# A change to a kernel

A Trainium2 kernel in Tile for eight cores. Each change is traced through the code before it is run; then its result is given, and at the end why.

## The inputs

From the reference program:

~~~python
kernel_name = 'mk_macaron_d1_jaxref_r8_d0baf5'
~~~

The reference program's inputs, by name, type and shape, before any split over the cores:

~~~text
L0_attn_x: bfloat16 [4, 1024, 128]
L0_attn_w_q12: bfloat16 [128, 256]
L0_attn_w_k12: bfloat16 [128, 256]
L0_attn_w_v: bfloat16 [128, 128]
L0_attn_lambda_q1: bfloat16 [128]
L0_attn_lambda_k1: bfloat16 [128]
L0_attn_lambda_q2: bfloat16 [128]
L0_attn_lambda_k2: bfloat16 [128]
L0_ffn_Wr: bfloat16 [8, 128]
L0_ffn_br: bfloat16 [8]
L0_ffn_W1: bfloat16 [8, 512, 128]
L0_ffn_b1: bfloat16 [8, 512]
L0_ffn_W2: bfloat16 [8, 128, 512]
L0_ffn_b2: bfloat16 [8, 128]
L0_ffn_gamma: bfloat16 [128]
L0_ffn_beta: bfloat16 [128]
~~~

## The kernel

This version passes the check below.

~~~python
from concourse import bass, mybir
from concourse.masks import make_identity
BF = mybir.dt.bfloat16
F32 = mybir.dt.float32
ALU = mybir.AluOpType
ACT = mybir.ActivationFunctionType
AX = mybir.AxisListType
EPS = 1e-5
D = 128
E = 8
COLD, SECOND, AHEAD = 4.98, 0.0, 0.12
SCALE = 128.0 ** -0.25
SAFE = (72.0 / 128.0) ** 4
def input_shard_spec():
    return {
        "L0_attn_x": (("core_a", "core_b"), "hbm", None),
        "L0_ffn_W1": (("core_a", "core_b", "hbm"), None, None),
        "L0_ffn_W2": (("core_a", "core_b", "hbm"), None, None),
        "L0_ffn_b1": (("core_a", "core_b", "hbm"), None),
    }
def ca(n, ptr=0):
    return 0.052 + n / 1200.0 + 0.095 * ptr
def cv(n, ptr=0):
    return (62 + n) / 960.0 + 0.065 * ptr
def cm(n):
    return n / 1950.0
class Bank:
    def __init__(self, kind):
        self.kind, self.ops, self.slot, self.left = kind, [], None, 0
    @property
    def t(self):
        return self.slot.tile
class Slot:
    def __init__(self, tile):
        self.tile, self.free = tile, 0.0
class Node:
    def __init__(self, opts, deps, banks, lat, bias, at):
        self.opts, self.banks, self.lat, self.bias, self.at = opts, banks, lat, bias, at
        self.deps = [d for d in deps if d is not None]
        self.succ, self.need, self.end, self.eng, self.level = [], 0, None, None, 0.0
class Graph:
    def __init__(self):
        self.nodes = []
        self.bias = 0.0
        self.arm = 0
    def op(self, opts, deps=(), banks=(), lat=None, bias=0.0, at=0.0):
        if isinstance(opts, tuple):
            opts = [opts]
        n = Node(opts, list(deps), [b for b in banks if b is not None], lat, bias + self.bias, at)
        n.arm = self.arm
        for d in n.deps:
            d.succ.append(n)
        for b in n.banks:
            b.ops.append(n)
        self.nodes.append(n)
        return n
    @staticmethod
    def gap(a, b_eng):
        if a.lat is not None:
            return a.lat
        if a.eng == "T":
            return 0.03 if b_eng == "T" else 0.2
        return 0.13
    def plan(self, slots, arm=1, prefix=()):
        nodes = [n for n in self.nodes if n.arm in (0, arm)]
        for n in reversed(nodes):
            n.level = min(o[1] for o in n.opts) + max([s.level + 0.15 for s in n.succ if s.arm in (0, arm)], default=0.0)
        for n in nodes:
            n.need, n.end = len(n.deps), None
            for b in n.banks:
                b.left, b.slot = len(b.ops), None
        for k in slots:
            for s in slots[k]:
                s.free = 0.0
        free, order, forced = {}, [], list(prefix)[::-1]
        ready = [n for n in nodes if n.need == 0]
        while ready:
            cand = []
            given = forced.pop() if forced else None
            for n in ready if given is None else [given[0]]:
                t0 = n.at
                for d in n.deps:
                    t0 = max(t0, d.end)
                want = [b for b in n.banks if b.slot is None]
                if want:
                    fs = sorted(s.free for s in slots[want[0].kind] if s.free is not None)
                    if len(fs) < len(want):
                        continue
                    t0 = max(t0, fs[len(want) - 1] + 0.15)
                best = None
                for i, (eng, cost, fn) in enumerate(n.opts):
                    if given is not None and i != given[1]:
                        continue
                    st = max([t0, free.get(eng, 0.0)] + [d.end + self.gap(d, eng) for d in n.deps])
                    if eng == "T" and st < COLD:
                        cost *= 1.63
                    if best is None or st + cost + SECOND * i < best[4]:
                        best = (st, st + cost, eng, fn, st + cost + SECOND * i, i)
                cand.append((best, n))
            if not cand:
                return None, 1e9
            first, eng = min((c[0][0], c[0][2]) for c in cand)
            (st, en, eng, fn, _, i), n = max((c for c in cand if c[0][2] == eng and c[0][0] <= first + AHEAD), key=lambda c: c[1].level + c[1].bias)
            for b in n.banks:
                if b.slot is None:
                    b.slot = min((s for s in slots[b.kind] if s.free is not None), key=lambda s: s.free)
                    b.slot.free = None
            if eng == "T":
                now = max(free.get("T", 0.0), 1.7)
                idle = [s for k in slots for s in slots[k] if s.free is not None and s.free + 0.3 < now]
                if idle:
                    k = (st - now - 0.03) / 0.107 if now < COLD else (st - now - 0.06) / 0.066 if now < 8.4 else 0.6 * (st - now - 0.1) / 0.066
                    if k >= 1:
                        order.append((int(k), min(idle, key=lambda s: s.free).tile, st, None, 0))
            order.append((0, fn, st, n, i))
            free[eng], n.end, n.eng = en, en, eng
            for b in n.banks:
                b.left -= 1
                if b.left == 0:
                    b.slot.free = max(o.end for o in b.ops)
            ready.remove(n)
            for s in n.succ:
                if s.arm in (0, arm):
                    s.need -= 1
                    if s.need == 0:
                        ready.append(s)
        assert all(n.end is not None for n in nodes)
        return order, max(n.end for n in nodes)
    def places(self, arm):
        return {b: b.slot for n in self.nodes if n.arm in (0, arm) for b in n.banks}
def kernel(tc, ins, outs):
    nc = tc.nc
    ins = {k: v[tuple(slice(None) for _ in v.shape)] for k, v in ins.items()}
    outr = outs[0][:, :, :].rearrange("b s d -> (b s) d").rearrange("(r p j) d -> p r j d", p=128, j=4)
    V, S, P, T = nc.vector, nc.scalar, nc.gpsimd, nc.tensor
    S.preload_act_table_set("natural_log_exp_and_others")
    pid = V.partition_id()
    partner = V.snap((pid + 1) % 2 + (pid // 2) * 2)
    groups = [list(range(8))]
    G = Graph()
    op = G.op
    with tc.sbuf_pool(name="c", bufs=1) as cp, tc.psum_pool(name="ps", bufs=1) as pp:
        slots = {}
        for kind, n in (("b", 4), ("o", 2), ("s", 2)):
            slots[kind] = [Slot(pp.tile([128, 512], F32, name="ps%s%d" % (kind, i))) for i in range(n)]
        cnt = [0]
        made, again = [], []
        def buf(shape, dt=F32, name="t"):
            if again:
                return again.pop()
            cnt[0] += 1
            made.append(None)
            made[-1] = cp.tile(shape, dt, name="%s_%d" % (name, cnt[0]))
            return made[-1]
        recvb = [buf([128, 8, w], BF, "recv") for w in (256, 128, 128)]
        fin = [buf([128, 8, w], BF, "fin") for w in (256, 128, 128)]
        w1t = [buf([128, E, w], BF, "w1t") for w in (128, 128, 256)]
        w2t = buf([128, E, 512], BF, "w2t")
        with tc.collective(replica_groups=groups, shared_outs=[t[:] for t in w1t + [w2t] + recvb + fin], sems=10) as cc, tc.manual_schedule():
            loaded = {}
            def load(eng, tile, src, key, at):
                eng.dma_start(out=tile, in_=src)
                loaded[key] = op(("L" + key, 0.0, None), at=at, lat=0.0)
            w1n = buf([128, 4, D], BF, "w1n")
            load(nc.sync, w1n[:], ins["L0_ffn_W1"][0].rearrange("(p c) d -> p c d", c=4), "w1", 2.35)
            xb = buf([128, 4, D], BF, "xb")
            load(nc.scalar, xb[:], ins["L0_attn_x"][0].rearrange("(p j) d -> p j d", j=4), "x", 2.85)
            b1o = buf([128, 4], BF, "b1o")
            load(nc.sync, b1o[:], ins["L0_ffn_b1"][0].rearrange("(p c) -> p c", c=4), "b1", 2.95)
            w2n = buf([128, 512], BF, "w2n")
            load(nc.scalar, w2n[:], ins["L0_ffn_W2"][0], "w2", 4.3)
            wrn = buf([8, D], BF, "wrn")
            load(nc.sync, wrn[:], ins["L0_ffn_Wr"], "wr", 3.5)
            brb = buf([128, 8], BF, "brb")
            load(nc.sync, brb[:], ins["L0_ffn_br"].unsqueeze(0).to_broadcast([128, 8]), "br", 3.8)
            b2n = buf([8, D], BF, "b2n")
            load(nc.sync, b2n[:], ins["L0_ffn_b2"], "b2", 4.2)
            wqk = buf([128, 512], BF, "wqk")
            load(nc.sync, wqk[:, 0:256], ins["L0_attn_w_q12"], "wq", 4.7)
            load(nc.sync, wqk[:, 256:512], ins["L0_attn_w_k12"], "wk", 5.1)
            gb = buf([128, 2, D], BF, "gb")
            load(nc.sync, gb[:, 0], ins["L0_ffn_gamma"].unsqueeze(0).to_broadcast([128, D]), "ga", 5.5)
            load(nc.sync, gb[:, 1], ins["L0_ffn_beta"].unsqueeze(0).to_broadcast([128, D]), "be", 5.9)
            wv = buf([128, 128], BF, "wv")
            load(nc.sync, wv[:], ins["L0_attn_w_v"], "wv", 6.3)
            lamv = buf([1, 4, D], BF, "lamv")
            for i, nm in enumerate(["q1", "k1", "q2", "k2"]):
                load(nc.sync, lamv[:, i], ins["L0_attn_lambda_" + nm].unsqueeze(0), nm, 14.0)
            epsb = buf([128, 1], F32, "epsb")
            V.memset(epsb[:], EPS)
            warm = buf([128, 264], BF, "warm")
            V.memset(warm[:], 0.0)
            probe = buf([1, 9], F32, "probe")
            V.memset(probe[:], 0.0)
            V.tensor_copy(out=probe[:, 8:9], in_=probe[:, bass.ds(partner, 1)])
            idb = buf([128, 128], BF, "idb")
            make_identity(nc, idb[:])
            idf = buf([128, 128], F32, "idf")
            P.tensor_copy(out=idf[:], in_=idb[:])
            onesf = buf([1, 128], F32, "onesf")
            P.memset(onesf[:], 1.0)
            start = op(("L0", 0.0, None), at=1.95)
            def evict(out, src, n, deps, bank, add=None):
                if add is None:
                    o = [("A", ca(n), lambda: S.copy(out=out, in_=src())), ("V", cv(n), lambda: V.tensor_copy(out=out, in_=src()))]
                else:
                    o = [("A", ca(n), lambda: S.activation(out=out, in_=src(), func=ACT.Identity, bias=add)), ("V", cv(n), lambda: V.tensor_scalar_add(out, src(), add))]
                return op(o, deps, [bank])
            self_order, xfer_order = [], []
            def bcast(out, src, sem, nbytes, deps, first=0.0):
                def go():
                    cc.remote_dma_broadcast_einops(out, src, remote_sem=cc.sems[sem], repeat="R p f -> S p R f")
                    cc.wait_inc(cc.sems[sem], 16, acquire=[out])
                tr = op(("P", 0.06 + first, go), list(deps) + self_order, lat=0.42)
                self_order[:] = [tr]
                xfer = op(("X", 1.46 * nbytes / 65536.0, None), [tr] + xfer_order, lat=0.5)
                xfer_order[:] = [xfer]
                return xfer
            def rstd(src, scale, n, deps, mul=0.0):
                ln, rs = buf([128, n], F32, "ln"), buf([128, n], F32, "rs")
                a = op(("A", 0.19, lambda: S.activation(out=ln[:], in_=src, func=ACT.Ln, bias=epsb[:], scale=scale)), deps)
                return rs, op(("A", 0.1, lambda: S.activation(out=rs[:], in_=ln[:], func=ACT.Exp, bias=mul, scale=-0.5)), [a])
            def stats(src, deps):
                st, mv = buf([128, len(deps), 6], F32, "st"), buf([128, len(deps), 2], F32, "mv")
                ag = []
                for j in range(len(deps)):
                    a = op(("V", 0.205, lambda j=j: V.bn_stats(out=st[:, j], in_=src[:, j])), [deps[j]])
                    ag.append(op(("V", 0.08, lambda j=j: V.bn_aggr(out=mv[:, j], in_=st[:, j])), [a]))
                rs, n = rstd(mv[:, :, 1], 1.0, len(deps), ag)
                return mv, rs, n, ag
            def stats1(src, dep, bias=0.0):
                st, mv = buf([128, 6], F32, "st"), buf([128, 2], F32, "mv")
                a = op(("V", 0.205, lambda: V.bn_stats(out=st[:], in_=src)), [dep], bias=bias)
                ag = op(("V", 0.08, lambda: V.bn_aggr(out=mv[:], in_=st[:])), [a], bias=bias)
                rs, n = rstd(mv[:, 1:2], 1.0, 1, [ag])
                n.bias += bias
                return mv, rs, n, ag
            def norm(dst, src, deps):
                mv, rs, n, ag = stats(src, deps)
                return [op([("V", cv(128, 1), lambda j=j: V.tensor_scalar(dst[:, j], src[:, j], mv[:, j, 0:1], rs[:, j:j + 1], ALU.subtract, ALU.mult)),
                            ("P", 0.5, lambda j=j: P.tensor_scalar(dst[:, j], src[:, j], mv[:, j, 0:1], rs[:, j:j + 1], ALU.subtract, ALU.mult))], [n, ag[j]]) for j in range(len(deps))]
            def own_expert():
                rs, b1s, be = buf([128, 4]), buf([128, 4]), buf([128, 4])
                nb = op(("V", 0.07, lambda: V.tensor_scalar_mul(b1s[:], b1o[:], 1.0 / D)), [loaded["b1"]], bias=60)
                res = []
                for g, (k0, m) in enumerate(((0, 1), (1, 1), (2, 2))):
                    sl = slice(k0, k0 + m)
                    wc, w1o = buf([128, m, D], BF), buf([128, 128 * m], BF)
                    a = op(("V", 0.06 + 0.135 * m, lambda sl=sl: V.reduce_sum(out=rs[:, sl], in_=w1n[:, sl], axis=AX.X)), [loaded["w1"]], bias=60)
                    b = op(("V", 0.08, lambda sl=sl: V.scalar_tensor_tensor(out=be[:, sl], in0=rs[:, sl], scalar=-1.0 / D, in1=b1s[:, sl], op0=ALU.mult, op1=ALU.add)), [a, nb], bias=60)
                    cs = []
                    for c in range(m):
                        k = k0 + c
                        cs.append(op([("V", 0.17, lambda c=c, k=k, wc=wc: V.tensor_scalar(wc[:, c], w1n[:, k], be[:, k:k + 1], None, ALU.add)),
                                      ("A", 0.3, lambda c=c, k=k, wc=wc: S.activation(out=wc[:, c], in_=w1n[:, k], func=ACT.Identity, bias=be[:, k:k + 1]))], [b], bias=60))
                    bk = Bank("b")
                    def tp(bk=bk, wc=wc, m=m):
                        for c in range(m):
                            T.matmul(bk.t[:, c * 128:(c + 1) * 128], lhsT=wc[:, c], rhs=idb[:], start=True, stop=True)
                    t = op(("T", 0.11 * m, tp), cs + [start], [bk], bias=60)
                    ev = evict(w1o[:], lambda bk=bk, m=m: bk.t[:, :128 * m], 128 * m, [t], bk)
                    ev.bias = 60
                    res.append(bcast(w1t[g][:], w1o[:], (0, 6, 9)[g], 32768 * m, [ev]))
                w2o, bk = buf([128, 512], BF), Bank("b")
                def tp2():
                    for c in range(4):
                        T.matmul(bk.t[:, c * 128:(c + 1) * 128], lhsT=w2n[:].rearrange("p (f c) -> p f c", c=4)[:, :, c], rhs=idb[:], start=True, stop=True)
                t = op(("T", 0.43, tp2), [loaded["w2"], start], [bk])
                ev = evict(w2o[:], lambda: bk.t[:], 512, [t], bk)
                res.append(bcast(w2t[:], w2o[:], 1, 131072, [ev]))
                return res
            *nw1, nw2 = own_expert()
            def w1tile(e, c):
                return w1t[c][:, e] if c < 2 else w1t[2][:, e, (c - 2) * 128:(c - 1) * 128]
            wrt, bkr = buf([128, 8]), Bank("s")
            n = op(("T", 0.1, lambda: T.matmul(bkr.t[:, 0:8], lhsT=wrn[:], rhs=idb[0:8, 0:8], start=True, stop=True)), [loaded["wr"], start], [bkr])
            nwr = op(("V", 0.08, lambda: V.tensor_copy(out=wrt[:], in_=bkr.t[:, 0:8])), [n], [bkr])
            hgb = buf([128, 2, D])
            nhgb = op(("P", 0.82, lambda: P.tensor_scalar_mul(hgb[:], gb[:], 0.5)), [loaded["ga"], loaded["be"]])
            class Ffn:
                def __init__(self, xin, deps):
                    m = self.m = len(deps)
                    t, tT, self.tb = buf([128, m, D]), buf([128, 128 * m]), buf([128, 128 * m], BF)
                    nt = norm(t, xin, deps)
                    bk = Bank("s")
                    def tp():
                        for j in range(m):
                            T.transpose(bk.t[:, j * 128:(j + 1) * 128], t[:, j], idf[:])
                    ntp = op(("T", 0.2 * m, tp), nt + [start], [bk])
                    self.ntb = evict(self.tb[:], lambda: bk.t[:, :128 * m], 128 * m, [ntp], bk, add=1.0)
                    ntT = evict(tT[:], lambda: bk.t[:, :128 * m], 128 * m, [ntp, self.ntb], bk)
                    lg = Bank("s")
                    def logits():
                        for j in range(m):
                            T.matmul(lg.t[:, j * 8:j * 8 + 8], lhsT=tT[:, j * 128:(j + 1) * 128], rhs=wrt[:], start=True, stop=True)
                    nl = op(("T", 0.15 * m, logits), [ntT, nwr], [lg])
                    L, m8, sel, sm, self.w = buf([128, m, 8]), buf([128, m, 8]), buf([128, m, 8]), buf([128, m]), buf([128, m, 8])
                    w = self.w
                    tiny = lambda f, deps, bk=None: op(("V", 0.088, f), deps, [bk])
                    nL = tiny(lambda: V.tensor_add(out=L[:], in0=lg.t[:, 0:8 * m].rearrange("p (j e) -> p j e", e=8), in1=brb[:].unsqueeze(1).to_broadcast([128, m, 8])), [nl, loaded["br"]], lg)
                    nm = [tiny(lambda j=j: V.max(out=m8[:, j], in_=L[:, j]), [nL]) for j in range(m)]
                    nsel = tiny(lambda: V.tensor_tensor(out=sel[:], in0=L[:], in1=m8[:, :, 1:2].to_broadcast([128, m, 8]), op=ALU.is_ge), nm)
                    nsub = tiny(lambda: V.tensor_sub(out=L[:], in0=L[:], in1=m8[:, :, 0:1].to_broadcast([128, m, 8])), nm + [nsel])
                    nex = op(("A", 0.11, lambda: S.activation(out=L[:], in_=L[:], func=ACT.Exp)), [nsub])
                    nmu = tiny(lambda: V.tensor_mul(out=L[:], in0=L[:], in1=sel[:]), [nex, nsel])
                    nsm = tiny(lambda: V.reduce_sum(out=sm[:], in_=L[:], axis=AX.X), [nmu])
                    nrc = tiny(lambda: V.reciprocal(out=sm[:], in_=sm[:]), [nsm])
                    self.nw = tiny(lambda: V.tensor_mul(out=w[:], in0=L[:], in1=sm[:].unsqueeze(2).to_broadcast([128, m, 8])), [nrc])
                    bw, bb = Bank("s"), Bank("s")
                    wT, self.acc = buf([8, 128 * m], BF), buf([128, m, D])
                    acc = self.acc
                    def wtp():
                        for j in range(m):
                            T.transpose(bw.t[0:8, j * 128:(j + 1) * 128], w[:, j], idf[:])
                    nwt = op(("T", 0.2 * m, wtp), [self.nw], [bw])
                    ne = evict(wT[:], lambda: bw.t[0:8, :128 * m], 128 * m, [nwt], bw)
                    def bias2():
                        for j in range(m):
                            T.matmul(bb.t[:, j * 128:(j + 1) * 128], lhsT=wT[:, j * 128:(j + 1) * 128], rhs=b2n[:], start=True, stop=True)
                    nb = op(("T", cm(128 * m), bias2), [ne, loaded["b2"]], [bb])
                    self.n0 = [op(("V", cv(128 * m), lambda: V.tensor_add(out=acc[:], in0=bb.t[:, :128 * m].rearrange("p (j d) -> p j d", d=D), in1=t[:])), [nb], [bb])]
                    self.h, self.ht, self.held, self.nh, self.nacc = {}, {}, [], {}, [None] * m
                    self.xin, self.xdeps = xin, deps
                    self.xh = buf([128, m, D])
                    xh = self.xh
                    self.nxh = op(("P", 0.06 + 0.295 * m, lambda: P.tensor_add(out=xh[:], in0=xin, in1=hgb[:, 1:2].to_broadcast([128, m, D]))), list(deps) + [nhgb], bias=-5)
                def act(self, n, bk):
                    h = buf([128, 512], BF, "h")
                    return h, op([("A", ca(512), lambda: S.activation(out=h[:], in_=bk.t[:], func=ACT.Relu)),
                                  ("V", cv(512), lambda: V.tensor_scalar_max(h[:], bk.t[:], 0.0))], [n], [bk])
                def up(self, a, b):
                    bk = Bank("b")
                    def mm():
                        for i, (e, c) in enumerate((a, b)):
                            T.matmul(bk.t[:, i * 256:(i + 1) * 256], lhsT=w1tile(e, c), rhs=self.tb[:], start=True, stop=True)
                    n = op(("T", cm(512), mm), [self.ntb, nw1[min(a[1], 2)]], [bk])
                    h, n = self.act(n, bk)
                    self.held.append(h)
                    for i, (e, c) in enumerate((a, b)):
                        self.h[e, c] = h[:, i * 256:(i + 1) * 256]
                        self.nh.setdefault(e, []).append(n)
                def up_tile(self, e, j):
                    bk = Bank("b")
                    def mm():
                        for c in range(4):
                            T.matmul(bk.t[:, c * 128:(c + 1) * 128], lhsT=w1tile(e, c), rhs=self.tb[:, j * 128:(j + 1) * 128], start=True, stop=True)
                    n = op(("T", cm(512), mm), [self.ntb] + nw1, [bk])
                    self.ht[e, j], n = self.act(n, bk)
                    self.nh[e, j] = [n]
                def hid(self, e, j, c):
                    return self.ht[e, j][:, c * 128:(c + 1) * 128] if (e, j) in self.ht else self.h[e, c][:, j * 128:(j + 1) * 128]
                def down(self, j):
                    w, acc = self.w, self.acc
                    nh = {e: self.nh.get((e, j)) or self.nh[e] for e in range(E)}
                    up = 3.0 - 3.0 * j
                    def mm(t, i, e):
                        for c in range(4):
                            T.matmul(t[:, i * 128:(i + 1) * 128], lhsT=self.hid(e, j, c), rhs=w2t[:, e, c * 128:(c + 1) * 128], start=(c == 0), stop=(c == 3))
                    def group(es):
                        bk, k = Bank("o"), len(es)
                        z = buf([128, k, D], F32, "z")
                        nd = [op(("T", cm(512), lambda i=i, e=e: mm(bk.t, i, e)), nh[e] + [nw2], [bk], bias=up) for i, e in enumerate(es)]
                        def zact():
                            for i, e in enumerate(es):
                                S.mul(z[:, i], bk.t[:, i * 128:(i + 1) * 128], w[:, j, e:e + 1])
                        nz = op([("V", cv(128 * k), lambda: V.tensor_tensor(out=z[:], in0=bk.t[:, 0:128 * k].rearrange("p (e d) -> p e d", d=D), in1=w[:, j, es[0]:es[0] + k].unsqueeze(2).to_broadcast([128, k, D]), op=ALU.mult)),
                                 ("A", 0.26 * k, zact)], nd + [self.nw], [bk], bias=up)
                        return z, nz
                    def add(x, y, n, d):
                        return op([("P", 0.14 + n / 490.0, lambda: P.tensor_add(out=x, in0=x, in1=y)), ("V", cv(n), lambda: V.tensor_add(out=x, in0=x, in1=y))], d, bias=up)
                    z1, n1 = group([0, 1, 2, 3])
                    behind = [n1] if G.arm else []
                    n1 = add(z1[:, 0:2], z1[:, 2:4], 256, [n1])
                    n1 = add(z1[:, 0], z1[:, 1], 128, [n1])
                    n1 = add(acc[:, j], z1[:, 0], 128, [n1] + self.n0)
                    z2, n2 = group([4, 5])
                    behind += [n2] if G.arm else []
                    n2 = add(z2[:, 0], z2[:, 1], 128, [n2])
                    n = add(acc[:, j], z2[:, 0], 128, [n1, n2])
                    for e in (6, 7):
                        bk = Bank("o" if e == 6 else "s")
                        nm = op(("T", cm(512), lambda bk=bk, e=e: mm(bk.t, 0, e)), nh[e] + [nw2] + behind, [bk], bias=up)
                        n = op(("V", cv(128, 1), lambda bk=bk, e=e: V.scalar_tensor_tensor(out=acc[:, j], in0=bk.t[:, 0:128], scalar=w[:, j, e:e + 1], in1=acc[:, j], op0=ALU.mult, op1=ALU.add)), [nm, self.nw, n], [bk], bias=up)
                    self.nacc[j] = n
                def post(self, res):
                    acc, xh = self.acc, self.xh
                    y, out = buf([128, self.m, D]), []
                    for j in range(self.m):
                        up = 3.0 - 3.0 * j
                        mv, rs, n, ag = stats1(acc[:, j], self.nacc[j], up)
                        ny = op(("V", cv(128, 1), lambda j=j, mv=mv: V.scalar_tensor_tensor(out=y[:, j], in0=acc[:, j], scalar=mv[:, 0:1], in1=hgb[:, 0], op0=ALU.subtract, op1=ALU.mult)), [ag, nhgb], bias=up)
                        out.append(op(("V", cv(128, 1), lambda j=j, rs=rs: V.scalar_tensor_tensor(out=res[:, j], in0=y[:, j], scalar=rs[:, 0:1], in1=xh[:, j], op0=ALU.mult, op1=ALU.add)), [ny, n, self.nxh], bias=up))
                    return out
            wqT, am, lam2 = buf([128, 4, 128], BF), buf([128, 2, 128], BF), buf([128, 2])
            bk1, bk2, bk3 = Bank("s"), Bank("s"), Bank("s")
            def wtp():
                for s in range(4):
                    T.matmul(bk1.t[:, s * 128:(s + 1) * 128], lhsT=wqk[:, s * 128:(s + 1) * 128], rhs=idb[:], start=True, stop=True)
            n = op(("T", cm(512), wtp), [loaded["wq"], loaded["wk"], start], [bk1], bias=24)
            n = evict(wqT[:].rearrange("p a b -> p (a b)"), lambda: bk1.t[:], 512, [n], bk1)
            def amm():
                for s in range(2):
                    T.matmul(bk2.t[:, s * 128:(s + 1) * 128], lhsT=wqT[:, s], rhs=wqT[:, 2 + s], start=True, stop=True)
            n = op(("T", cm(256), amm), [n], [bk2], bias=24)
            nam = op(("A", ca(256), lambda: S.mul(am[:].rearrange("p a b -> p (a b)"), bk2.t[:, 0:256], SCALE)), [n], [bk2], bias=24)
            bkn, fro, gram, gi, gf = Bank("s"), buf([128, 2]), buf([128, 2, 128]), buf([1, 1], mybir.dt.int32, "gi"), buf([1, 1])
            ones1 = buf([128, 1])
            P.memset(ones1[:], 1.0)
            def gmm():
                for s in range(2):
                    T.matmul(bkn.t[:, s * 128:(s + 1) * 128], lhsT=am[:, s], rhs=am[:, s], start=True, stop=True)
            n = op(("T", cm(256), gmm), [nam], [bkn], bias=65)
            n = [op(("A", ca(128, 1), lambda s=s: S.activation(out=gram[:, s], in_=bkn.t[:, s * 128:(s + 1) * 128], func=ACT.Square, accum_out=fro[:, s:s + 1])), [n], [bkn], bias=65) for s in range(2)]
            bkt = Bank("s")
            n = op(("T", 0.2, lambda: T.matmul(bkt.t[0:1, 0:2], lhsT=ones1[:], rhs=fro[:], start=True, stop=True)), n, [bkt], bias=65)
            n = op(("V", 0.07, lambda: V.tensor_reduce(out=gf[:], in_=bkt.t[0:1, 0:2], axis=AX.X, op=ALU.max)), [n], [bkt], bias=65)
            nsafe = op(("V", 0.07, lambda: V.tensor_scalar(gi[:], gf[:], SAFE, None, ALU.is_le)), [n], bias=65)
            lt, ls, l1 = buf([1, 2, D]), buf([1, 2]), buf([1, 2])
            n0 = op(("P", 0.4, lambda: P.tensor_mul(out=lt[:, 0], in0=lamv[:, 0], in1=lamv[:, 1])), [loaded["q1"], loaded["k1"]], bias=-12)
            n1 = op(("P", 0.4, lambda: P.tensor_mul(out=lt[:, 1], in0=lamv[:, 2], in1=lamv[:, 3])), [loaded["q2"], loaded["k2"]], bias=-12)
            n = op(("V", 0.35, lambda: V.reduce_sum(out=ls[:], in_=lt[:], axis=AX.X)), [n0, n1], bias=-12)
            n = op(("A", 0.1, lambda: S.activation(out=ls[:], in_=ls[:], func=ACT.Exp)), [n], bias=-12)
            nl1 = op(("P", 0.1, lambda: P.memset(l1[:], 1.0)), [n0], bias=-12)
            n = op(("V", 0.07, lambda: V.tensor_sub(out=l1[:, 1:2], in0=ls[:, 1:2], in1=ls[:, 0:1])), [n, nl1], bias=-12)
            n = op(("V", 0.07, lambda: V.tensor_scalar_add(l1[:, 1:2], l1[:, 1:2], -0.8)), [n], bias=-12)
            n = op(("T", 0.2, lambda: T.matmul(bk3.t[:, 0:2], lhsT=onesf[:], rhs=l1[:], start=True, stop=True)), [n], [bk3], bias=-12)
            nlam = op(("V", 0.07, lambda: V.tensor_copy(out=lam2[:], in_=bk3.t[:, 0:2])), [n], [bk3], bias=-12)
            x1, x2 = buf([128, 4, D]), buf([128, 4, D])
            kT = [buf([128, 2, w], BF, "kT") for w in (256, 128, 128)]
            qT = [buf([128, 2, w], BF, "qT") for w in (256, 128, 128)]
            nkt = {}
            def flat(t):
                return t[:].rearrange("p a b -> p (a b)")
            def ktile(c, kk):
                return kT[0][:, kk // 2, (kk % 2) * 128:(kk % 2 + 1) * 128] if c == 0 else kT[1 + kk // 2][:, kk % 2]
            def qtile(hf, s, q):
                return qT[0][:, s, q * 128:(q + 1) * 128] if hf == 0 else qT[1 + q][:, s]
            vv = buf([128, 8, 132], BF, "vv")
            P.memset(vv[:, :, 128:129], 1.0)
            xo = [buf([128, 2, D], BF, "xo") for h in range(2)]
            nx1, nq, nk, nx2, nvk = [None] * 2, [None] * 2, [None] * 2, [None] * 2, {}
            def chain(hf, f):
                hx = x1[:, 2 * hf:2 * hf + 2]
                nx1[hf] = f.post(hx)
                tt = buf([128, 2, D], BF)
                nown = []
                for j in range(2):
                    mv, rs, n, ag = stats1(hx[:, j], nx1[hf][j], 3.0 - 3.0 * j)
                    n = op(("V", cv(128, 1), lambda j=j, mv=mv, rs=rs: V.tensor_scalar(tt[:, j], hx[:, j], mv[:, 0:1], rs[:, 0:1], ALU.subtract, ALU.mult)), [n, ag], bias=3.0 - 3.0 * j)
                    bk = Bank("s")
                    n = op(("T", cm(128), lambda j=j, bk=bk: T.matmul(bk.t[:, 0:128], lhsT=tt[:, j], rhs=idb[:], start=True, stop=True)), [n], [bk], bias=3.0 - 3.0 * j)
                    own = kT[0][:, 0, j * 128:(j + 1) * 128] if hf == 0 else kT[1 + j][:, 0]
                    nown.append(evict(own, lambda bk=bk: bk.t[:, :128], 128, [n], bk))
                nk[hf], nq[hf] = [], []
                for p, js in ([(0, [0, 1])] if hf == 0 else [(1, [0]), (2, [1])]):
                    share(hf, p, js, [nown[j] for j in js])
            gate = []
            def share(hf, p, js, own):
                w = 128 * len(js)
                nr = bcast(recvb[p][:], kT[p][:, 0], (2, 3, 7)[p], 256 * w, own + [nsafe], 0.94 * (p == 0))
                if p == 0:
                    gate.append(self_order[0])
                bq = Bank("b")
                def qp():
                    for s in range(2):
                        T.matmul(bq.t[:, s * w:(s + 1) * w], lhsT=am[:, s], rhs=kT[p][:, 0], start=True, stop=True)
                n = op(("T", cm(2 * w), qp), own + [nam], [bq])
                nq[hf].append(evict(flat(qT[p]), lambda: bq.t[:, 0:2 * w], 2 * w, [n], bq))
                npc = op(("V", 0.15, lambda: V.tensor_copy(out=kT[p][:, 1:2], in_=recvb[p][:, bass.ds(partner, 1), :])), [nr])
                nk[hf] += own + [npc]
                bv, k0, m = Bank("s"), (0, 4, 6)[p], 2 * len(js)
                for i in range(m):
                    nkt[k0 + i] = [npc] if 2 * i >= m else own
                def vp():
                    for i in range(m):
                        T.matmul(bv.t[:, i * 128:(i + 1) * 128], lhsT=flat(kT[p])[:, i * 128:(i + 1) * 128], rhs=wv[:], start=True, stop=True)
                n = op(("T", cm(128 * m), vp), own + [npc, loaded["wv"]], [bv])
                n = evict(vv[:, k0:k0 + m, 0:128], lambda: bv.t[:, 0:128 * m].rearrange("p (a b) -> p a b", b=128), 128 * m, [n], bv)
                for i in range(m):
                    nvk[k0 + i] = n
            prs, ne, st = {}, {}, []
            for hf in range(2):
                st.append((buf([128, 2, 2, 2]), buf([128, 2, 2, 2])))
            def scores(hf, c):
                nm, l = st[hf]
                for q in range(2):
                    prs[hf, c, q] = pr = [ff[0].held[2 * (4 * hf + 2 * c + q) + s] for s in range(2)]
                    for s in range(2):
                        bk = Bank("b")
                        def mm(bk=bk, s=s, q=q):
                            for i, p in enumerate([0] if c == 0 else [1, 2]):
                                w = 512 if c == 0 else 256
                                T.matmul(bk.t[:, i * w:(i + 1) * w], lhsT=qtile(hf, s, q), rhs=flat(kT[p]), start=True, stop=True)
                        n = op(("T", cm(512), mm), nk[c] + nq[hf] + gate, [bk])
                        n = op(("V", cv(512), lambda bk=bk, s=s, q=q: V.tensor_reduce(out=nm[:, q, c, s:s + 1], in_=bk.t[:], axis=AX.X, op=ALU.max, negate=True)), [n], [bk])
                        ne[hf, c, q, s] = op(("A", ca(512, 2), lambda bk=bk, s=s, q=q, pr=pr: S.activation(out=pr[s][:], in_=bk.t[:], func=ACT.Exp, bias=nm[:, q, c, s:s + 1], accum_out=l[:, q, c, s:s + 1])), [n], [bk])
            lam4 = lam2[:].unsqueeze(1).unsqueeze(1).to_broadcast([128, 2, 2, 2])
            ln02 = buf([128, 1])
            V.memset(ln02[:], -1.6094379124341003)
            def combine(hf):
                nm, l = st[hf]
                alle = [ne[hf, c, q, s] for c in range(2) for q in range(2) for s in range(2)]
                m, ex, le, ls = buf([128, 2, 2]), buf([128, 2, 2, 2]), buf([128, 2, 2, 2]), buf([128, 2, 2])
                tiny = lambda f, deps: op(("V", 0.08, f), deps)
                n = tiny(lambda: V.tensor_tensor(out=m[:], in0=nm[:, :, 0], in1=nm[:, :, 1], op=ALU.min), alle)
                n = tiny(lambda: V.tensor_sub(out=ex[:], in0=m[:].unsqueeze(2).to_broadcast([128, 2, 2, 2]), in1=nm[:]), [n])
                n = op(("A", 0.1, lambda: S.activation(out=ex[:], in_=ex[:], func=ACT.Exp)), [n])
                nle = tiny(lambda: V.tensor_mul(out=le[:], in0=ex[:], in1=l[:]), [n])
                n = tiny(lambda: V.tensor_add(out=ls[:], in0=le[:, :, 0], in1=le[:, :, 1]), [nle])
                nel = tiny(lambda: V.tensor_mul(out=ex[:], in0=ex[:], in1=lam4), [nle, nlam])
                n = tiny(lambda: V.reciprocal(out=ls[:], in_=ls[:]), [n])
                nex = tiny(lambda: V.tensor_mul(out=ex[:], in0=ex[:], in1=ls[:].unsqueeze(2).to_broadcast([128, 2, 2, 2])), [n, nel])
                nx2[hf] = []
                for q in range(2):
                    dg, pT, o = buf([128, 4, 128], BF, "dg"), buf([128, 8, 128], BF, "pT"), Bank("o")
                    ss = buf([128, 1])
                    npv = []
                    for c in range(2):
                        nd = []
                        for s in range(2):
                            i = 2 * c + s
                            nd.append(op([("V", 0.165, lambda i=i, c=c, s=s, q=q, dg=dg: V.tensor_scalar_mul(dg[:, i], idb[:], ex[:, q, c, s:s + 1])),
                                          ("A", ca(128, 1), lambda i=i, c=c, s=s, q=q, dg=dg: S.mul(dg[:, i], idb[:], ex[:, q, c, s:s + 1])),
                                          ("P", 0.5, lambda i=i, c=c, s=s, q=q, dg=dg: P.tensor_scalar_mul(dg[:, i], idb[:], ex[:, q, c, s:s + 1]))], [nex]))
                        bk = Bank("b")
                        def tp(c=c, q=q, dg=dg, bk=bk):
                            for kk in range(4):
                                for s in range(2):
                                    T.matmul(bk.t[:, kk * 128:(kk + 1) * 128], lhsT=prs[hf, c, q][s][:, kk * 128:(kk + 1) * 128], rhs=dg[:, 2 * c + s], start=(s == 0), stop=(s == 1))
                        n = op(("T", cm(1024), tp), nd, [bk])
                        n = evict(pT[:, 4 * c:4 * c + 4].rearrange("p a b -> p (a b)"), lambda bk=bk: bk.t[:], 512, [n], bk)
                        def pv(c=c, pT=pT, o=o):
                            for k in range(4 * c, 4 * c + 4):
                                T.matmul(o.t[:, 0:128], lhsT=pT[:, k], rhs=vv[:, k, 0:128], start=(k == 0), stop=(k == 7))
                        npv.append(op(("T", cm(512), pv), [n] + [nvk[k] for k in range(4 * c, 4 * c + 4)] + npv, [o]))
                    sq = buf([128, 128])
                    nss = op(("A", ca(128, 1), lambda sq=sq, o=o, ss=ss: S.activation(out=sq[:], in_=o.t[:, 0:128], func=ACT.Square, accum_out=ss[:])), npv, [o])
                    r2, nr = rstd(ss[:], 1.0 / D, 1, [nss], mul=ln02[:])
                    nx2[hf].append(op(("V", cv(128, 1), lambda q=q, o=o, r2=r2: V.scalar_tensor_tensor(out=x2[:, 2 * hf + q], in0=o.t[:, 0:128], scalar=r2[:], in1=x1[:, 2 * hf + q], op0=ALU.mult, op1=ALU.add)), [nr, nx1[hf][q]], [o]))
            pro, npo, nfe = {}, {}, {}
            def scores_t(t, kp):
                hf, q = t // 2, t % 2
                pro[t, kp] = pr = ff[0].held[4 * t + kp][:] if hf == 0 else ff[1].ht[4 * q + kp, 0][:]
                bk = Bank("b")
                def mm():
                    for i in range(2):
                        k = 2 * kp + i
                        T.matmul(bk.t[:, i * 256:(i + 1) * 256], lhsT=ktile(k // 4, k % 4), rhs=qT[0][:, :, q * 128:(q + 1) * 128] if hf == 0 else flat(qT[1 + q]), start=True, stop=True)
                n = op(("T", cm(512), mm), nkt[2 * kp] + nkt[2 * kp + 1] + [nq[hf][0] if hf == 0 else nq[hf][q]] + gate, [bk])
                nfe[t, kp] = op(("A", ca(512), lambda: S.activation(out=pr, in_=bk.t[:], func=ACT.Exp)), [n], [bk])
            def outs_t(t):
                hf, q = t // 2, t % 2
                ob = Bank("o")
                last = []
                for kp in range(4):
                    def pv(kp=kp):
                        if kp == 0:
                            T.matmul(ob.t[:, 0:258], lhsT=warm[:, 0:128], rhs=warm[:, 0:258], start=True, stop=False)
                        for i in range(2):
                            for s in range(2):
                                T.matmul(ob.t[:, s * 129:(s + 1) * 129], lhsT=pro[t, kp][:, i * 256 + s * 128:i * 256 + (s + 1) * 128], rhs=vv[:, 2 * kp + i, 0:129], start=False, stop=(kp == 3 and i == 1 and s == 1))
                    last = [op(("T", cm(516 + 258 * (kp == 0)), pv), last + ff[1].nacc * (kp == 0) + [nfe[t, kp], nvk[2 * kp], nvk[2 * kp + 1]], [ob])]
                r, u, y, sq, ss = buf([128, 2]), buf([128, 128]), buf([128, 128]), buf([128, 128]), buf([128, 1])
                up = 0.0
                n = op(("V", 0.09, lambda r=r, ob=ob: V.reciprocal(out=r[:], in_=ob.t[:, 0:258].rearrange("p (s e) -> p s e", e=129)[:, :, 128])), last, [ob], bias=up)
                n = op(("V", 0.08, lambda r=r: V.tensor_mul(out=r[:], in0=r[:], in1=lam2[:])), [n, nlam], bias=up)
                nu = op([("A", ca(128, 1), lambda r=r, u=u, ob=ob: S.mul(u[:], ob.t[:, 129:257], r[:, 1:2])),
                         ("V", cv(128, 1), lambda r=r, u=u, ob=ob: V.tensor_scalar_mul(u[:], ob.t[:, 129:257], r[:, 1:2]))], [n], [ob], bias=up)
                n = op(("V", cv(128, 1), lambda r=r, u=u, y=y, ob=ob: V.scalar_tensor_tensor(out=y[:], in0=ob.t[:, 0:128], scalar=r[:, 0:1], in1=u[:], op0=ALU.mult, op1=ALU.add)), [n, nu], [ob], bias=up)
                nss = op(("A", ca(128, 1), lambda y=y, sq=sq, ss=ss: S.activation(out=sq[:], in_=y[:], func=ACT.Square, accum_out=ss[:])), [n], bias=up)
                r2, nr = rstd(ss[:], 1.0 / D, 1, [nss], mul=ln02[:])
                nx2[hf][q] = op(("V", cv(128, 1), lambda q=q, y=y, r2=r2: V.scalar_tensor_tensor(out=x2[:, 2 * hf + q], in0=y[:], scalar=r2[:], in1=x1[:, 2 * hf + q], op0=ALU.mult, op1=ALU.add)), [nr, nx1[hf][q]], bias=up)
            def finish(p, ts, deps):
                m, j0 = len(ts), ts[0] % 2
                n = bcast(fin[p][:], xo[ts[0] // 2][:, j0:j0 + m].rearrange("p a b -> p (a b)"), (4, 5, 8)[p], 32768 * m, deps)
                op(("SP", 1.5, lambda: nc.sync.dma_start(out=outr[:, :, ts[0]:ts[0] + m], in_=fin[p][:].rearrange("p r (j d) -> p r j d", d=D))), [n])
            xs = [xb[:, 0:2], xb[:, 2:4]]
            ff = []
            for hf in range(2):
                G.bias = 20.5 - 20.0 * hf
                ff.append(Ffn(xs[hf], [loaded["x"]] * 2))
            for hf in range(2):
                G.bias = 20.0 - 20.0 * hf
                if hf == 0:
                    for c in range(2):
                        for e in range(0, E, 2):
                            ff[hf].up((e, c), (e + 1, c))
                    for e in range(E):
                        ff[hf].up((e, 2), (e, 3))
                for j in range(2):
                    if hf == 1:
                        G.bias = 2.5 - 2.5 * j
                        for e in range(E):
                            ff[hf].up_tile(e, j)
                    ff[hf].down(j)
                G.bias = 40.0 + hf
                chain(hf, ff[hf])
            def true_max():
                G.bias = 1.0
                scores(0, 0)
                G.bias = 2.0
                scores(1, 0)
                G.bias = 15.0
                scores(0, 1)
                G.bias = 16.0
                combine(0)
                G.bias = 3.0
                scores(1, 1)
                G.bias = 4.0
                combine(1)
            def bounded():
                nx2[:] = [[None, None], [None, None]]
                for t in range(4):
                    for kp in range(4):
                        G.bias = 60.0 - 8.0 * t - 0.5 * kp
                        scores_t(t, kp)
                    G.bias = 61.0 - 8.0 * t
                    outs_t(t)
            def second():
                done = {}
                for ts in ([0], [1], [2, 3]):
                    G.bias = 11.0 - 2.5 * ts[0]
                    f = Ffn(x2[:, ts[0]:ts[-1] + 1], [nx2[t // 2][t % 2] for t in ts])
                    for j, t in enumerate(ts):
                        G.bias = 10.5 - 1.25 * t
                        for e in range(E):
                            f.up_tile(e, j)
                        f.down(j)
                    G.bias = 12.5 - 2.25 * ts[0]
                    for t, n in zip(ts, f.post(xo[ts[0] // 2][:, ts[0] % 2:ts[0] % 2 + len(ts)])):
                        done[t] = n
                for p, ts in enumerate(([0, 1], [2], [3])):
                    G.bias = 12.0 - 4.0 * (p > 0)
                    finish(p, ts, [done[t] for t in ts])
            sent = list(self_order), list(xfer_order)
            G.arm = 1
            bounded()
            del made[:]
            second()
            again[:] = made[::-1]
            self_order[:], xfer_order[:] = sent
            G.arm = 2
            held, again[:] = list(again), []
            true_max()
            again[:] = held
            second()
            assert not again
            order, _ = G.plan(slots, 1)
            cut = [o[3] for o in order].index(gate[0])
            head = [(o[3], o[4]) for o in order[:cut] if o[3] is not None]
            assert nsafe in [h[0] for h in head]
            where = G.places(1)
            other, _ = G.plan(slots, 2, head)
            other = other[max(i for i, o in enumerate(other) if o[3] is head[-1][0]) + 1:]
            elsewhere = G.places(2)
            def emit(seq, at):
                for b in at:
                    b.slot = at[b]
                for k, f, st, n, i in seq:
                    if k == 0 and f is not None:
                        f()
                    for i in range(k):
                        T.matmul(f[:, 0:128], lhsT=idb[:], rhs=warm[:, 0:128], start=True, stop=True)
            emit(order[:cut], where)
            safe = nc.values_load(gi[:, 0:1], min_val=0, max_val=1)
            with tc.If(safe > 0) as cmp:
                emit(order[cut:], where)
            with cmp.Else():
                emit(other, elsewhere)
~~~

## The check

Each version is built for the chip and then run in the instruction-level simulator with its race detector on. The run must end, and the outputs must be finite and agree with the reference within bounds. A version can fail by a data race, a semaphore race, a deadlock, NaN or inf, wrong values, a read of memory that it has not written, or a refusal by the build. The simulator fills memory that was never written with NaN and refuses most reads of bytes that still belong to an earlier tile. Tile gives a tile its slot at its first write; tiles of one tag take their slots in the order in which the code first writes them, while other ready work may be reordered; a deadlock over slots is found when the kernel is built.

## Change 1, to the kernel above

~~~diff
--- before.py
+++ after.py
@@ -296,16 +296,16 @@
                     nl = op(("T", 0.15 * m, logits), [ntT, nwr], [lg])
                     L, m8, sel, sm, self.w = buf([128, m, 8]), buf([128, m, 8]), buf([128, m, 8]), buf([128, m]), buf([128, m, 8])
                     w = self.w
-                    tiny = lambda f, deps, bk=None: op(("V", 0.088, f), deps, [bk])
+                    tiny = lambda f, deps, bk=None, g=None: op([("V", 0.088, f)] + ([("P", 0.14 + m / 60.0, g)] if g else []), deps, [bk])
                     nL = tiny(lambda: V.tensor_add(out=L[:], in0=lg.t[:, 0:8 * m].rearrange("p (j e) -> p j e", e=8), in1=brb[:].unsqueeze(1).to_broadcast([128, m, 8])), [nl, loaded["br"]], lg)
                     nm = [tiny(lambda j=j: V.max(out=m8[:, j], in_=L[:, j]), [nL]) for j in range(m)]
                     nsel = tiny(lambda: V.tensor_tensor(out=sel[:], in0=L[:], in1=m8[:, :, 1:2].to_broadcast([128, m, 8]), op=ALU.is_ge), nm)
-                    nsub = tiny(lambda: V.tensor_sub(out=L[:], in0=L[:], in1=m8[:, :, 0:1].to_broadcast([128, m, 8])), nm + [nsel])
+                    nsub = tiny(lambda: V.tensor_sub(out=L[:], in0=L[:], in1=m8[:, :, 0:1].to_broadcast([128, m, 8])), nm + [nsel], g=lambda: P.tensor_sub(out=L[:], in0=L[:], in1=m8[:, :, 0:1].to_broadcast([128, m, 8])))
                     nex = op(("A", 0.11, lambda: S.activation(out=L[:], in_=L[:], func=ACT.Exp)), [nsub])
-                    nmu = tiny(lambda: V.tensor_mul(out=L[:], in0=L[:], in1=sel[:]), [nex, nsel])
+                    nmu = tiny(lambda: V.tensor_mul(out=L[:], in0=L[:], in1=sel[:]), [nex, nsel], g=lambda: P.tensor_mul(out=L[:], in0=L[:], in1=sel[:]))
                     nsm = tiny(lambda: V.reduce_sum(out=sm[:], in_=L[:], axis=AX.X), [nmu])
                     nrc = tiny(lambda: V.reciprocal(out=sm[:], in_=sm[:]), [nsm])
-                    self.nw = tiny(lambda: V.tensor_mul(out=w[:], in0=L[:], in1=sm[:].unsqueeze(2).to_broadcast([128, m, 8])), [nrc])
+                    self.nw = tiny(lambda: V.tensor_mul(out=w[:], in0=L[:], in1=sm[:].unsqueeze(2).to_broadcast([128, m, 8])), [nrc], g=lambda: P.tensor_mul(out=w[:], in0=L[:], in1=sm[:].unsqueeze(2).to_broadcast([128, m, 8])))
                     bw, bb = Bank("s"), Bank("s")
                     wT, self.acc = buf([8, 128 * m], BF), buf([128, m, D])
                     acc = self.acc
@@ -388,8 +388,8 @@
                     for j in range(self.m):
                         up = 3.0 - 3.0 * j
                         mv, rs, n, ag = stats1(acc[:, j], self.nacc[j], up)
-                        ny = op(("V", cv(128, 1), lambda j=j, mv=mv: V.scalar_tensor_tensor(out=y[:, j], in0=acc[:, j], scalar=mv[:, 0:1], in1=hgb[:, 0], op0=ALU.subtract, op1=ALU.mult)), [ag, nhgb], bias=up)
-                        out.append(op(("V", cv(128, 1), lambda j=j, rs=rs: V.scalar_tensor_tensor(out=res[:, j], in0=y[:, j], scalar=rs[:, 0:1], in1=xh[:, j], op0=ALU.mult, op1=ALU.add)), [ny, n, self.nxh], bias=up))
+                        ny = op([("V", cv(128, 1), lambda j=j, mv=mv: V.scalar_tensor_tensor(out=y[:, j], in0=acc[:, j], scalar=mv[:, 0:1], in1=hgb[:, 0], op0=ALU.subtract, op1=ALU.mult)), ("P", 0.5, lambda j=j, mv=mv: P.scalar_tensor_tensor(out=y[:, j], in0=acc[:, j], scalar=mv[:, 0:1], in1=hgb[:, 0], op0=ALU.subtract, op1=ALU.mult))], [ag, nhgb], bias=up)
+                        out.append(op([("V", cv(128, 1), lambda j=j, rs=rs: V.scalar_tensor_tensor(out=res[:, j], in0=y[:, j], scalar=rs[:, 0:1], in1=xh[:, j], op0=ALU.mult, op1=ALU.add)), ("P", 0.5, lambda j=j, rs=rs: P.scalar_tensor_tensor(out=res[:, j], in0=y[:, j], scalar=rs[:, 0:1], in1=xh[:, j], op0=ALU.mult, op1=ALU.add))], [ny, n, self.nxh], bias=up))
                     return out
             wqT, am, lam2 = buf([128, 4, 128], BF), buf([128, 2, 128], BF), buf([128, 2])
             bk1, bk2, bk3 = Bank("s"), Bank("s"), Bank("s")
@@ -446,7 +446,7 @@
                 nown = []
                 for j in range(2):
                     mv, rs, n, ag = stats1(hx[:, j], nx1[hf][j], 3.0 - 3.0 * j)
-                    n = op(("V", cv(128, 1), lambda j=j, mv=mv, rs=rs: V.tensor_scalar(tt[:, j], hx[:, j], mv[:, 0:1], rs[:, 0:1], ALU.subtract, ALU.mult)), [n, ag], bias=3.0 - 3.0 * j)
+                    n = op([("V", cv(128, 1), lambda j=j, mv=mv, rs=rs: V.tensor_scalar(tt[:, j], hx[:, j], mv[:, 0:1], rs[:, 0:1], ALU.subtract, ALU.mult)), ("P", 0.5, lambda j=j, mv=mv, rs=rs: P.tensor_scalar(tt[:, j], hx[:, j], mv[:, 0:1], rs[:, 0:1], ALU.subtract, ALU.mult))], [n, ag], bias=3.0 - 3.0 * j)
                     bk = Bank("s")
                     n = op(("T", cm(128), lambda j=j, bk=bk: T.matmul(bk.t[:, 0:128], lhsT=tt[:, j], rhs=idb[:], start=True, stop=True)), [n], [bk], bias=3.0 - 3.0 * j)
                     own = kT[0][:, 0, j * 128:(j + 1) * 128] if hf == 0 else kT[1 + j][:, 0]
~~~

### Trace

1. The diff, in order.
 - `tiny` in `Ffn.__init__` gains `g=None`. With `g` it adds a second option `("P", 0.14 + m / 60.0, g)`.
 - `nsub`, `nmu` and `self.nw` pass a `g` that repeats the Vector lambda with `P.`. They touch `L`, `m8`, `sel`, `sm`, `w`, each `[128, m, 8]` or `[128, m]`, fp32.
 - `post`: `ny` and the final op gain a `P.scalar_tensor_tensor` option. They touch `acc`, `mv`, `hgb`, `y`, `rs`, `xh`, `res`.
 - `chain`: the normalise op gains a `P.tensor_scalar` option over `hx`, `mv`, `rs`, `tt`.
 - No bank, semaphore, tag, shape or dependency list changes.

2. `tiny` as Python. `op([("V", 0.088, f)] + ([("P", ...)] if g else []), deps, [bk])`: with `g` absent the list has one entry, and `op` keeps a list as it is. `[bk]` with None is filtered by `if b is not None`. `nL` passes `lg` as the third positional argument, still `bk`. `m` is 2 for the first two Ffn objects and 1, 1, 2 in `second()`, so the P cost is 0.173 or 0.157. The `tiny` in `combine` is another lambda. Nothing breaks here.

3. Does any new GpSimd form touch PSUM? The Trainium skill's PSUM page says GpSimd can neither read nor write it.
 - `nsub`, `nmu`, `nw`: `L`, `m8`, `sel`, `sm`, `w` all come from `buf`, hence `cp.tile` in the `sbuf_pool`. The one logits op reading `lg.t` is `nL`, which received no `g`.
 - `post`: `acc`, `y`, `xh`, `hgb`, `mv`, `rs` are `buf`; `res` is a slice of `x1` (fp32) or `xo` (bf16), both `buf`.
 - `chain`: `tt` bf16, `hx` a slice of `x1`.
 The scalar_tensor_tensor in `down` and `outs_t` that read `bk.t` or `ob.t` remain Vector only. No PSUM operand reaches P.

4. Are the operand forms legal on GpSimd? `P.tensor_scalar` with two `[128, 1]` pointer scalars, subtract then mult, is already an option in `norm`. `P.tensor_add` with a `to_broadcast` operand is issued for `nxh`, a Pool-only op, so stride-0 inputs do run there; `tensor_sub` and `tensor_mul` are the same tensor-tensor family, and `tensor_mul` is issued for `lt`. `P.scalar_tensor_tensor` is new: a pointer scalar, two SBUF fp32 tensors, outputs fp32 or bf16. The Trainium skill does not say whether GpSimd has this instruction; no printed line issues it on `P`. The operands break no stated rule (full 128 partitions, SBUF, one pointer scalar). This remains the exposed point, neither closed nor shown to fail.

5. Late binding. In `post`, the loop variables are bound: `lambda j=j, mv=mv:` and `lambda j=j, rs=rs:`. In `chain`, `j=j, mv=mv, rs=rs`. `tt` and `hx` are locals of one `chain` call; `y`, `acc`, `xh`, `res` are locals of one `post` call. For j=0 and j=1 the P lambda therefore names the same column as its V twin. In `Ffn` the lambdas capture `L`, `m8`, `sel`, `sm`, `w`, locals of one constructor. No option writes a different place.

6. Order for the in-place `L`. `nsub` has deps `nm + [nsel]`; so `sel`, which reads `L`, is emitted before `L` is overwritten. `nex` follows `nsub`, `nmu` follows `nex` and `nsel`, `nsm` follows `nmu`, `nrc` follows `nsm`, `nw` follows `nrc`. `plan` makes a node ready only when `s.need == 0`, so emission respects these whichever engine is chosen. With V to P to A to P hops, could a read go stale? Tile generates the waits from recorded accesses in emitted order; a P reader of a V write is a cross-engine dependency and gets one. For P after P, the GPSIMD page warns that cores start the next instruction early, so that pair too rests on the wait that Tile generates from the recorded accesses. Closed.

7. `y` and `acc`. `ny` depends on `[ag, nhgb]`, `ag` on `bn_stats` of `acc[:, j]`, and that on `nacc[j]`. The last op depends on `[ny, n, self.nxh]`, where `n` is `rs`. `hgb` is written by `nhgb`, `xh` by `nxh`. All written before read.

8. Is the chosen option carried across the two arms? `head` stores `(o[3], o[4])`, and `o[4]` is `i`, the option index. In the second `plan` the test `if given is not None and i != given[1]: continue` forces the same engine, so head times and slots repeat: for an `nsub` put on P in arm 1, index 1 is replayed. `other` is cut after `head[-1][0]`. The two arms agree on head buffers and banks.

9. Can the new timings exhaust slots, making `if not cand: return None, 1e9` reached? The changed ops own no bank, but they sit between bank uses. In `Ffn`, `lg` is released at `nL`, before `nsub`; `bw` and `bb` are taken after `nw`. In `chain`, `bk` is taken after the normalise. None holds a bank while waiting on P, so no new hold-and-wait appears. `buf` counts are unchanged too: `made[::-1]` still matches, `assert not again` holds.

10. Do P ops behind broadcasts hang? `go` issues the broadcast and `cc.wait_inc` on `cc.sems[sem]` for a count of 16. If P is held there, later P ops wait for transfers already sent by every core with the same program; each broadcast depends on earlier ones through `self_order`, and no broadcast's input depends on a later P op. The existing `add` already offers P the same position. The engine of `wait_inc` is not printed, but either reading is acyclic.

11. Moved order against reused buffers. `scores_t` overwrites `ff[0].held` only after `gate`, which depends on both `own` of half 0 and so on both `down` calls. For t=2, `ff[1].ht[0..3, 0]` follows `nq[1][0]`, hence `nacc[0]`. For t=3, `ht[4, 0]` and `ht[5, 0]` follow `nq[1][1]`, hence `nacc[1]`, not `nacc[0]` explicitly. Could a schedule put it ahead of `down(0)`? `up = 3.0 - 3.0 * j` and the bias step 2.5 favour j=0, and t=3 carries a lower bias than t=2. A flip would need the whole j=1 chain to finish before j=0's matmuls; a Pool option on a few small ops does not plausibly cause that.

12. Numbers. Each P twin has identical operators and operand order; fp32 elementwise arithmetic stays inside the same rounding class. No accumulator or integer form enters.

13. Weighing. No race, semaphore or slot fault follows from the printed lines. The riskiest new access is `P.scalar_tensor_tensor`, whose operands step 3 shows to be SBUF only and whose ordering step 7 closes; what remains is a builder refusal of that instruction on Pool, which nothing printed establishes. The forecast is a pass, with a refusal as the main alternative.

Verdict before the run: it passes the check (chance of passing: 72 in 100).

### Result

The version was refused by the build.

~~~text
ValueError: I-1777: Engine Pool is invalid for TensorScalarPtr instruction. Must be DVE. A scalar_tensor_tensor runs only on the Vector engine (DVE), and the compiler refuses the program. Use nc.vector.scalar_tensor_tensor
~~~

## Trying a fix

The message rejects a TensorScalarPtr instruction on Pool and says that scalar_tensor_tensor runs only on DVE. Step 4 of the trace left this form open as the one new instruction. Change 1 gave both scalar_tensor_tensor ops of post, ny and the one appended to out, a second option ("P", 0.5, ...) that calls P.scalar_tensor_tensor. plan takes the option with the earlier end, so at some point it chose P over V, and emit then called the refused builder; which of the two lines came first is not in the message. The repair has to leave no such call for plan to choose, so both ops become Vector only. No other printed line calls P.scalar_tensor_tensor. P.tensor_scalar in chain is the form norm already offers, so it and the three options of tiny stay. Splitting each fused op in two on P would add intermediate rounding or writes without need.

~~~diff
--- before.py
+++ after.py
@@ -389,6 +389,7 @@
                         up = 3.0 - 3.0 * j
                         mv, rs, n, ag = stats1(acc[:, j], self.nacc[j], up)
-                        ny = op([("V", cv(128, 1), lambda j=j, mv=mv: V.scalar_tensor_tensor(out=y[:, j], in0=acc[:, j], scalar=mv[:, 0:1], in1=hgb[:, 0], op0=ALU.subtract, op1=ALU.mult)), ("P", 0.5, lambda j=j, mv=mv: P.scalar_tensor_tensor(out=y[:, j], in0=acc[:, j], scalar=mv[:, 0:1], in1=hgb[:, 0], op0=ALU.subtract, op1=ALU.mult))], [ag, nhgb], bias=up)
-                        out.append(op([("V", cv(128, 1), lambda j=j, rs=rs: V.scalar_tensor_tensor(out=res[:, j], in0=y[:, j], scalar=rs[:, 0:1], in1=xh[:, j], op0=ALU.mult, op1=ALU.add)), ("P", 0.5, lambda j=j, rs=rs: P.scalar_tensor_tensor(out=res[:, j], in0=y[:, j], scalar=rs[:, 0:1], in1=xh[:, j], op0=ALU.mult, op1=ALU.add))], [ny, n, self.nxh], bias=up))
+                        ny = op((
+                            "V", cv(128, 1), lambda j=j, mv=mv: V.scalar_tensor_tensor(out=y[:, j], in0=acc[:, j], scalar=mv[:, 0:1], in1=hgb[:, 0], op0=ALU.subtract, op1=ALU.mult)), [ag, nhgb], bias=up)
+                        out.append(op(("V", cv(128, 1), lambda j=j, rs=rs: V.scalar_tensor_tensor(out=res[:, j], in0=y[:, j], scalar=rs[:, 0:1], in1=xh[:, j], op0=ALU.mult, op1=ALU.add)), [ny, n, self.nxh], bias=up))
                     return out
             wqT, am, lam2 = buf([128, 4, 128], BF), buf([128, 2, 128], BF), buf([128, 2])
~~~

With both post ops on V, plan can no longer emit the refused instruction. The Pool options left use tensor_sub, tensor_mul and tensor_scalar on SBUF operands, forms the tensor-tensor and norm code already issues there. No buffer, bank or semaphore changes. The risk left is the new order that plan draws: a bank choice that stalls it, or a reuse of held or ht that another order upsets. Dependencies still cover the changed ops, so a pass is likely. Chance of passing: 88 in 100.

The patched version passed the check.

The pass confirms that the two Pool options of `post` carried the fault; the patched version was not run on a chip. The patch cures the fault for the check and gives up the Pool choice for `ny` and the `res` write, keeping four others. Which engines `plan` chose in the passing version is not shown.

## Why change 1 failed

The deciding rule comes from the message: this instruction belongs to one engine, wherever its operands lie. An option is only a candidate, since `emit` calls the chosen lambda alone, so the refusal implies that at least one Pool option was chosen; for which `Ffn` and `j` is not named. Before the change both ops of `post` offered "V" alone, which protected them.

On a chip. The build refuses this version, so no program exists and nothing reaches a chip.

The trace in hindsight. Step 4 reached the exact place and then left it "neither closed nor shown to fail". Step 13 turned that open question of legality into a pass. It named a builder refusal as the main alternative, but sound operands and order say nothing about whether the instruction is legal on that engine.

The printed code held a strong hint, though no proof: `norm`, `add`, `nxh` and the `dg` ops offer Pool for `tensor_scalar`, `tensor_add` and `tensor_scalar_mul`, while in the kernel before the change every `scalar_tensor_tensor`, the SBUF-only ones in `own_expert` and `post` included, is on `V`.

Step 9 was wrong to say that no bank is held while waiting on P. In `down` the `nd` matmuls take an "o" bank without depending on `self.nw`, and `nz`, which reads that bank, needs `self.nw`, now a possible Pool op. That wait stood there before the change with `self.nw` on V, so it is not a new hold-and-wait.

Step 10 was also loose: `cc.wait_inc` in its default form executes nothing and does not hold Pool, so the worry there closes on that fact. Step 11 closed the t=3 reuse on "does not plausibly", not on a dependency. Tile orders accesses by the emitted sequence, but an overwrite emitted too early would give wrong values. The patched version passed, so the order that `plan` drew for it did no such harm; that says nothing of other orders.

To carry over. When a change offers an existing op to another engine as a scheduling option, check that engine's support for each instruction by name, apart from its operands: `scalar_tensor_tensor` is refused on Pool, while `tensor_add` (`nxh`) and `tensor_scalar_mul` by a constant (`nhgb`), which the passing kernel offers on Pool alone, pass there.
